# First version of a DLRM interaction and top-MLP kernel in raw Bass: gathers, per-sample Gram matrices, pair packing, three dense layers

A Trainium2 kernel in raw Bass, reviewed for correctness before it was run.

## The reference

~~~python
import numpy as np
import jax
import jax.numpy as jnp
def _softmax(x, axis=-1):
    return jax.nn.softmax(x, axis=axis)
def _gelu(x):
    return jax.nn.gelu(x, approximate=True)
def _silu(x):
    return jax.nn.silu(x)
def _sigmoid(x):
    return jax.nn.sigmoid(x)
def _layernorm(x, axis=-1, eps=1e-05):
    m = jnp.mean(x, axis=axis, keepdims=True)
    v = jnp.var(x, axis=axis, keepdims=True)
    return (x - m) / jnp.sqrt(v + eps)
def _scatter_add(tgt, idx, src, axis=0):
    return tgt.at[idx].add(src)
def _segment_sum(src, seg, n):
    return jax.ops.segment_sum(src, seg, n)
kernel_name = 'mk_dlrm_tower_d1_rec_r8_1f0086'
def setup_inputs(seed: int=0):
    np.random.seed(seed)
    _w = jnp.asarray
    def _rec_inputs():
        import jax
        import jax.numpy as jnp
        _tk = jax.random.key(seed)
        ids = jnp.stack([jax.random.randint(jax.random.fold_in(_tk, 200 + f), (2048,), 0, v, jnp.int32) for f, v in enumerate([1000, 1250, 1250, 1250, 1250, 1250, 12500, 1250, 12500, 12500, 125000, 12500, 1250, 1250, 1250, 12500, 1250, 12500, 12500, 1250, 1000, 1000, 12500, 1250, 1250, 1000])], axis=1)
        tbl_0 = 0.05 * jax.random.normal(jax.random.fold_in(_tk, 500 + 0), (1000, 128), jnp.float32)
        tbl_1 = 0.05 * jax.random.normal(jax.random.fold_in(_tk, 500 + 1), (1250, 128), jnp.float32)
        tbl_2 = 0.05 * jax.random.normal(jax.random.fold_in(_tk, 500 + 2), (1250, 128), jnp.float32)
        tbl_3 = 0.05 * jax.random.normal(jax.random.fold_in(_tk, 500 + 3), (1250, 128), jnp.float32)
        tbl_4 = 0.05 * jax.random.normal(jax.random.fold_in(_tk, 500 + 4), (1250, 128), jnp.float32)
        tbl_5 = 0.05 * jax.random.normal(jax.random.fold_in(_tk, 500 + 5), (1250, 128), jnp.float32)
        tbl_6 = 0.05 * jax.random.normal(jax.random.fold_in(_tk, 500 + 6), (12500, 128), jnp.float32)
        tbl_7 = 0.05 * jax.random.normal(jax.random.fold_in(_tk, 500 + 7), (1250, 128), jnp.float32)
        tbl_8 = 0.05 * jax.random.normal(jax.random.fold_in(_tk, 500 + 8), (12500, 128), jnp.float32)
        tbl_9 = 0.05 * jax.random.normal(jax.random.fold_in(_tk, 500 + 9), (12500, 128), jnp.float32)
        tbl_10 = 0.05 * jax.random.normal(jax.random.fold_in(_tk, 500 + 10), (125000, 128), jnp.float32)
        tbl_11 = 0.05 * jax.random.normal(jax.random.fold_in(_tk, 500 + 11), (12500, 128), jnp.float32)
        tbl_12 = 0.05 * jax.random.normal(jax.random.fold_in(_tk, 500 + 12), (1250, 128), jnp.float32)
        tbl_13 = 0.05 * jax.random.normal(jax.random.fold_in(_tk, 500 + 13), (1250, 128), jnp.float32)
        tbl_14 = 0.05 * jax.random.normal(jax.random.fold_in(_tk, 500 + 14), (1250, 128), jnp.float32)
        tbl_15 = 0.05 * jax.random.normal(jax.random.fold_in(_tk, 500 + 15), (12500, 128), jnp.float32)
        tbl_16 = 0.05 * jax.random.normal(jax.random.fold_in(_tk, 500 + 16), (1250, 128), jnp.float32)
        tbl_17 = 0.05 * jax.random.normal(jax.random.fold_in(_tk, 500 + 17), (12500, 128), jnp.float32)
        tbl_18 = 0.05 * jax.random.normal(jax.random.fold_in(_tk, 500 + 18), (12500, 128), jnp.float32)
        tbl_19 = 0.05 * jax.random.normal(jax.random.fold_in(_tk, 500 + 19), (1250, 128), jnp.float32)
        tbl_20 = 0.05 * jax.random.normal(jax.random.fold_in(_tk, 500 + 20), (1000, 128), jnp.float32)
        tbl_21 = 0.05 * jax.random.normal(jax.random.fold_in(_tk, 500 + 21), (1000, 128), jnp.float32)
        tbl_22 = 0.05 * jax.random.normal(jax.random.fold_in(_tk, 500 + 22), (12500, 128), jnp.float32)
        tbl_23 = 0.05 * jax.random.normal(jax.random.fold_in(_tk, 500 + 23), (1250, 128), jnp.float32)
        tbl_24 = 0.05 * jax.random.normal(jax.random.fold_in(_tk, 500 + 24), (1250, 128), jnp.float32)
        tbl_25 = 0.05 * jax.random.normal(jax.random.fold_in(_tk, 500 + 25), (1000, 128), jnp.float32)
        _rk = jax.random.fold_in(_tk, 7)
        r_bottom_output = -0.000520686 + 1.00062 * jax.random.normal(jax.random.fold_in(_rk, 101), (2048, 128), jnp.float32)
        W_top1 = 0.0456912 * jax.random.normal(jax.random.fold_in(_tk, 801), (479, 512), jnp.float32)
        W_top2 = 0.0441942 * jax.random.normal(jax.random.fold_in(_tk, 802), (512, 256), jnp.float32)
        W_top3 = 0.0625 * jax.random.normal(jax.random.fold_in(_tk, 803), (256, 1), jnp.float32)
        b_top1 = jnp.zeros((512,), jnp.float32)
        b_top2 = jnp.zeros((256,), jnp.float32)
        return (r_bottom_output, ids, tbl_0, tbl_1, tbl_2, tbl_3, tbl_4, tbl_5, tbl_6, tbl_7, tbl_8, tbl_9, tbl_10, tbl_11, tbl_12, tbl_13, tbl_14, tbl_15, tbl_16, tbl_17, tbl_18, tbl_19, tbl_20, tbl_21, tbl_22, tbl_23, tbl_24, tbl_25, W_top1, b_top1, W_top2, b_top2, W_top3)
    r_bottom_output, ids, tbl_0, tbl_1, tbl_2, tbl_3, tbl_4, tbl_5, tbl_6, tbl_7, tbl_8, tbl_9, tbl_10, tbl_11, tbl_12, tbl_13, tbl_14, tbl_15, tbl_16, tbl_17, tbl_18, tbl_19, tbl_20, tbl_21, tbl_22, tbl_23, tbl_24, tbl_25, W_top1, b_top1, W_top2, b_top2, W_top3 = _rec_inputs()
    def _L0_rec_setup():
        import jax, jax.numpy as jnp
        import numpy as np
        NUM_FEATURES = 27
        _TRIU_I, _TRIU_J = np.triu_indices(NUM_FEATURES, k=1)
        key = jax.random.key(seed)
        k1, k2 = jax.random.split(key)
        bottom_output = jax.random.normal(k1, (2048, 128), dtype=jnp.float32)
        embeddings = jax.random.normal(k2, (2048, 26, 128), dtype=jnp.float32)
        return {'bottom_output': bottom_output, 'embeddings': embeddings}
    _L0_rec_all = _L0_rec_setup()
    _L0_rec_in = {k: v for k, v in _L0_rec_all.items() if k in ()}
    del _L0_rec_all
    return {'r_bottom_output': r_bottom_output, 'ids': ids, 'tbl_0': tbl_0, 'tbl_1': tbl_1, 'tbl_2': tbl_2, 'tbl_3': tbl_3, 'tbl_4': tbl_4, 'tbl_5': tbl_5, 'tbl_6': tbl_6, 'tbl_7': tbl_7, 'tbl_8': tbl_8, 'tbl_9': tbl_9, 'tbl_10': tbl_10, 'tbl_11': tbl_11, 'tbl_12': tbl_12, 'tbl_13': tbl_13, 'tbl_14': tbl_14, 'tbl_15': tbl_15, 'tbl_16': tbl_16, 'tbl_17': tbl_17, 'tbl_18': tbl_18, 'tbl_19': tbl_19, 'tbl_20': tbl_20, 'tbl_21': tbl_21, 'tbl_22': tbl_22, 'tbl_23': tbl_23, 'tbl_24': tbl_24, 'tbl_25': tbl_25, 'W_top1': W_top1, 'b_top1': b_top1, 'W_top2': W_top2, 'b_top2': b_top2, 'W_top3': W_top3}
def reference(r_bottom_output, ids, tbl_0, tbl_1, tbl_2, tbl_3, tbl_4, tbl_5, tbl_6, tbl_7, tbl_8, tbl_9, tbl_10, tbl_11, tbl_12, tbl_13, tbl_14, tbl_15, tbl_16, tbl_17, tbl_18, tbl_19, tbl_20, tbl_21, tbl_22, tbl_23, tbl_24, tbl_25, W_top1, b_top1, W_top2, b_top2, W_top3):
    import jax
    import jax.numpy as jnp
    def _L0_rec_ref(bottom_output, embeddings):
        import jax, jax.numpy as jnp
        import numpy as np
        NUM_FEATURES = 27
        _TRIU_I, _TRIU_J = np.triu_indices(NUM_FEATURES, k=1)
        all_emb = jnp.concatenate([bottom_output[:, None, :], embeddings], axis=1)
        gram = jnp.einsum('bfd,bgd->bfg', all_emb, all_emb)
        return gram[:, _TRIU_I, _TRIU_J]
    e = jnp.stack([tbl_0[ids[:, 0]], tbl_1[ids[:, 1]], tbl_2[ids[:, 2]], tbl_3[ids[:, 3]], tbl_4[ids[:, 4]], tbl_5[ids[:, 5]], tbl_6[ids[:, 6]], tbl_7[ids[:, 7]], tbl_8[ids[:, 8]], tbl_9[ids[:, 9]], tbl_10[ids[:, 10]], tbl_11[ids[:, 11]], tbl_12[ids[:, 12]], tbl_13[ids[:, 13]], tbl_14[ids[:, 14]], tbl_15[ids[:, 15]], tbl_16[ids[:, 16]], tbl_17[ids[:, 17]], tbl_18[ids[:, 18]], tbl_19[ids[:, 19]], tbl_20[ids[:, 20]], tbl_21[ids[:, 21]], tbl_22[ids[:, 22]], tbl_23[ids[:, 23]], tbl_24[ids[:, 24]], tbl_25[ids[:, 25]]], axis=1)
    z = _L0_rec_ref(r_bottom_output, e)
    z = z.reshape(z.shape[0], -1)
    h = jnp.concatenate([z, r_bottom_output], axis=1)
    h = jnp.maximum(h @ W_top1 + b_top1, 0.0)
    h = jnp.maximum(h @ W_top2 + b_top2, 0.0)
    y = h @ W_top3
    return y
_drawn_inputs = setup_inputs
def setup_inputs(seed=0):
    import zlib
    import numpy as np
    out = dict(_drawn_inputs(seed))
    spreads = {'b_top1': (0.0, 0.1), 'b_top2': (0.0, 0.1)}
    factors = {}
    for name, (base, spread) in spreads.items():
        noise = np.random.default_rng([zlib.crc32(name.encode()), seed]).standard_normal(out[name].shape)
        drawn = base * np.exp(spread * noise) if base else spread * noise
        out[name] = jnp.asarray(drawn.astype(out[name].dtype))
    for name, factor in factors.items():
        out[name] = (out[name] * factor).astype(out[name].dtype)
    return out
~~~

## The kernel

A first version; none has passed the check yet.

The kernel computes the DLRM tower for 2048 samples in eight steps of two 128-sample tiles. GpSimd gathers 26 embedding rows per sample. TensorE transposes every feature and forms one 27x27 Gram matrix per sample, four samples side by side in the four partition quadrants, and a VectorE 32x32 block transpose brings samples back onto partitions. A cyclic layout (feature g against the next 13) lets one skewed copy pack all 351 pairs, with the rows of `W_top1` permuted on the host to match. The first step is peeled, the others run in hardware loops, and hand-written semaphores order everything.

~~~python
import concourse.bass as bass
from concourse import mybir
from contextlib import ExitStack
BATCH = 2048
D = 128
N_TABLES = 26
N_FEAT = N_TABLES + 1
P = 128
TILES = BATCH // P
PAIR = 2
STEPS = TILES // PAIR
MB = PAIR * P
GROUP = 4
GROUPS = -(-N_FEAT // GROUP)
FPAD = GROUPS * GROUP
QUAD = 32
HALF = N_FEAT // 2
ROWS_PER_K = 9
KT = N_FEAT // ROWS_PER_K
KP = ROWS_PER_K * HALF
TROW = N_FEAT + HALF
H1, H2 = 512, 256
NT1, NT2 = H1 // P, H2 // P
def group_features(j):
    return range(j * GROUP, min((j + 1) * GROUP, N_FEAT))
def group_tables(j):
    return [f - 1 for f in group_features(j) if f > 0]
def dlrm_tower(nc, bottom, ids, tables, w1_pairs, w1_bottom, b1, w2, b2, w3, y):
    fp32 = mybir.dt.float32
    ACT = mybir.ActivationFunctionType
    ALU = mybir.AluOpType
    ctx = ExitStack()
    with ctx:
        def sb(name, shape, dt=fp32):
            return ctx.enter_context(nc.sbuf_tensor(name, shape, dt))
        def ps(name, shape):
            return ctx.enter_context(nc.psum_tensor(name, shape, fp32))
        def sem(name):
            return ctx.enter_context(nc.semaphore(name))
        ids_sb = sb("ids_sb", [P, PAIR, N_TABLES], mybir.dt.uint32)
        emb = sb("emb", [P, PAIR, N_FEAT, D])
        embT = sb("embT", [D, PAIR, P, FPAD])
        gramT = sb("gramT", [P, PAIR, N_FEAT + 1, TROW])
        pairs = sb("pairs", [P, PAIR, KT * KP])
        pairsT = sb("pairsT", [KP, KT, PAIR, P])
        w1z_sb = sb("w1z_sb", [KP, KT, H1])
        w1b_sb = sb("w1b_sb", [D, H1])
        w2_sb = sb("w2_sb", [P, NT1, H2])
        w3_sb = sb("w3_sb", [P, NT2])
        b1_sb = sb("b1_sb", [P, NT1])
        b2_sb = sb("b2_sb", [P, NT2])
        h1_sb = sb("h1_sb", [P, NT1, MB])
        h2_sb = sb("h2_sb", [P, NT2, MB])
        y_sb = sb("y_sb", [1, STEPS, MB])
        ident = sb("ident", [P, P])
        tr_ps = [ps(f"tr_ps{i}", [D, GROUP, P]) for i in range(2)]
        gram_ps = ps("gram_ps", [P, QUAD, QUAD])
        pairs_ps = ps("pairs_ps", [KP, 4, P])
        mlp_ps = [ps(f"mlp_ps{i}", [P, 512]) for i in range(2)]
        s_ids = [sem(f"ids_loaded_{s}") for s in range(PAIR)]
        s_bot = [sem(f"bottom_loaded_{s}") for s in range(PAIR)]
        s_w = sem("weights_loaded")
        s_id0 = sem("ident_zeroed")
        s_ident = sem("ident_ready")
        s_gz = sem("gram_psum_zeroed")
        s_emb = [[sem(f"gathered_{s}_{j}") for j in range(GROUPS)] for s in range(PAIR)]
        s_tr = sem("group_transposed")
        s_evA = sem("embT_by_act")
        s_evV = sem("embT_by_dve")
        s_gram = sem("gram_done")
        s_gT = sem("gram_transposed")
        s_wrap = sem("gram_wrapped")
        s_pack = sem("pairs_packed")
        s_pt = sem("pairs_transposed")
        s_pev = sem("pairsT_ready")
        s_m1 = sem("h1_products")
        s_h1 = sem("h1_ready")
        s_m2 = sem("h2_products")
        s_h2 = sem("h2_ready")
        s_m3 = sem("y_product")
        s_y = sem("y_ready")
        s_out = sem("y_stored")
        n_odd = GROUPS // 2
        n_even = GROUPS - n_odd
        block = ctx.enter_context(nc.Block())
        @block.sync
        def _(sp):
            def load_tile(step, slot):
                t = step * PAIR + slot
                sp.dma_start(ids_sb[:, slot, :], ids[:, bass.ds(t, 1), :].rearrange("p t f -> p (t f)")).then_inc(s_ids[slot], 16)
                sp.dma_start(emb[:, slot, 0, :], bottom[bass.ds(t * P, P), :]).then_inc(s_bot[slot], 16)
            for slot in range(PAIR):
                load_tile(0, slot)
            sp.dma_start(w1z_sb[:, :, :], w1_pairs.rearrange("(k p) n -> p k n", p=KP)).then_inc(s_w, 16)
            sp.dma_start(w1b_sb[:, :], w1_bottom).then_inc(s_w, 16)
            sp.dma_start(w2_sb[:, :, :], w2.rearrange("(k p) n -> p k n", p=P)).then_inc(s_w, 16)
            sp.dma_start(w3_sb[:, :], w3).then_inc(s_w, 16)
            sp.dma_start(b1_sb[:, :], b1).then_inc(s_w, 16)
            sp.dma_start(b2_sb[:, :], b2).then_inc(s_w, 16)
            with sp.Fori(1, STEPS) as step:
                for slot in range(PAIR):
                    sp.wait_ge(s_tr, GROUPS * (PAIR * (step - 1) + slot + 1))
                    load_tile(step, slot)
            sp.wait_ge(s_y, STEPS)
            sp.dma_start(y.rearrange("b o -> o b"), y_sb[:, :, :].rearrange("o s m -> o (s m)")).then_inc(s_out, 16)
            sp.wait_ge(s_out, 16)
        @block.gpsimd
        def _(pool):
            pool.memset(ident[:, :], 0.0).then_inc(s_id0, 1)
            pool.wait_ge(s_id0, 1)
            pool.affine_select(out=ident[:, :], in_=ident[:, :], compare_op=ALU.not_equal, fill=1.0,
                               base=0, pattern=[[-1, P]], channel_multiplier=1).then_inc(s_ident, 1)
            def gather(step, slot, wait):
                pool.wait_ge(s_ids[slot], 16 * (step + 1))
                for j in range(GROUPS):
                    if wait:
                        pool.wait_ge(s_tr, GROUPS * PAIR * (step - 1) + GROUPS * slot + j + 1)
                        pool.nop(nofuse=True)
                    for f in group_tables(j):
                        pool.indirect_dma_start(
                            out=emb[:, slot, f + 1, :], out_offset=None, in_=tables[f],
                            in_offset=bass.IndirectOffsetOnAxis(
                                ap=ids_sb[:, slot, f:f + 1], axis=0),
                        ).then_inc(s_emb[slot][j], 16)
            for slot in range(PAIR):
                gather(0, slot, False)
            with pool.Fori(1, STEPS) as step:
                for slot in range(PAIR):
                    gather(step, slot, True)
        @block.tensor
        def _(pe):
            def tile(step, slot, first):
                t = step * PAIR + slot
                for j in range(GROUPS):
                    feats = group_features(j)
                    pe.wait_ge(s_emb[slot][j], 16 * len(group_tables(j)) * (step + 1))
                    if j == 0:
                        pe.wait_ge(s_bot[slot], 16 * (step + 1))
                    bank = tr_ps[j % 2]
                    if j >= 2:
                        pe.wait_ge(*((s_evA, t * n_odd + (j - 1) // 2) if j % 2 else (s_evV, t * n_even + j // 2)))
                    for i, f in enumerate(feats):
                        last = pe.transpose(bank[:, i, :], emb[:, slot, f, :], ident[:, :])
                    last.then_inc(s_tr, 1)
                pe.wait_ge(s_evA, (t + 1) * n_odd)
                pe.wait_ge(s_evV, (t + 1) * n_even)
                if first:
                    pe.wait_ge(s_gz, 1)
                for q in range(QUAD):
                    for s in range(P // QUAD):
                        e = embT[:, slot, s * QUAD + q, 0:N_FEAT]
                        last = pe.matmul(gram_ps[s * QUAD:s * QUAD + N_FEAT, q, 0:N_FEAT], e, e,
                                         start=True, stop=True)
                last.then_inc(s_gram, 1)
                pe.wait_ge(s_pack, t + 1)
                if not first:
                    pe.wait_ge(s_pev, t)
                for k in range(KT):
                    last = pe.transpose(pairs_ps[:, k, :], pairs[:, slot, k * KP:(k + 1) * KP], ident[:, :])
                last.then_inc(s_pt, 1)
            def mlp(step, first):
                for n in range(NT1):
                    bank = mlp_ps[n % 2]
                    if n >= 2:
                        pe.wait_ge(s_h1, step * NT1 + n - 1)
                    elif n == 0 and not first:
                        pe.wait_ge(s_h2, step * NT2)
                        pe.wait_ge(s_y, step)
                    if n == 0:
                        pe.wait_ge(s_pev, (step + 1) * PAIR)
                    out = bank[:, 0:MB]
                    for k in range(KT):
                        pe.matmul(out, w1z_sb[:, k, n * P:(n + 1) * P],
                                  pairsT[:, k, :, :].rearrange("p s b -> p (s b)"), start=(k == 0), stop=False)
                    pe.matmul(out, w1b_sb[:, n * P:(n + 1) * P], embT[:, :, :, 0],
                              start=False, stop=True).then_inc(s_m1, 1)
                pe.wait_ge(s_h1, (step + 1) * NT1)
                for n in range(NT2):
                    for k in range(NT1):
                        last = pe.matmul(mlp_ps[n][:, 0:MB], w2_sb[:, k, n * P:(n + 1) * P], h1_sb[:, k, :],
                                         start=(k == 0), stop=(k == NT1 - 1))
                    last.then_inc(s_m2, 1)
                pe.wait_ge(s_h2, (step + 1) * NT2)
                for k in range(NT2):
                    last = pe.matmul(mlp_ps[0][0:1, 0:MB], w3_sb[:, k:k + 1], h2_sb[:, k, :],
                                     start=(k == 0), stop=(k == NT2 - 1))
                last.then_inc(s_m3, 1)
            pe.wait_ge(s_ident, 1)
            pe.wait_ge(s_w, 16 * 6)
            for slot in range(PAIR):
                tile(0, slot, slot == 0)
            mlp(0, True)
            with pe.Fori(1, STEPS) as step:
                for slot in range(PAIR):
                    tile(step, slot, False)
                mlp(step, False)
        def copy_group(copy, eng, s_done, step, slot, j):
            eng.wait_ge(s_tr, (step * PAIR + slot) * GROUPS + j + 1)
            n = len(group_features(j))
            copy(embT[:, slot, :, j * GROUP:j * GROUP + n],
                 tr_ps[j % 2][:, 0:n, :].rearrange("p f b -> p b f")).then_inc(s_done, 1)
        @block.scalar
        def _(act):
            def step_of(step, first):
                for slot in range(PAIR):
                    for j in range(1, GROUPS, 2):
                        copy_group(nc.scalar.copy, act, s_evA, step, slot, j)
                    t = step * PAIR + slot
                    act.wait_ge(s_gT, t + 1)
                    nc.scalar.copy(gramT[:, slot, HALF + 1:N_FEAT, N_FEAT:TROW],
                                   gramT[:, slot, HALF + 1:N_FEAT, 0:HALF]).then_inc(s_wrap, 1)
                    act.wait_ge(s_wrap, t + 1)
                    skew = gramT[:, slot, :, :].rearrange("p g f -> p (g f)")[:, 1:1 + N_FEAT * (TROW + 1)]
                    nc.scalar.copy(pairs[:, slot, :].rearrange("p (g c) -> p g c", c=HALF),
                                   skew.rearrange("p (g c) -> p g c", c=TROW + 1)[:, :, 0:HALF]).then_inc(s_pack, 1)
                for n in range(NT1):
                    act.wait_ge(s_m1, step * NT1 + n + 1)
                    nc.scalar.activation(h1_sb[:, n, :], mlp_ps[n % 2][:, 0:MB], ACT.Relu,
                                         bias=b1_sb[:, n:n + 1]).then_inc(s_h1, 1)
                for n in range(NT2):
                    act.wait_ge(s_m2, step * NT2 + n + 1)
                    if n == 0 and not first:
                        act.wait_ge(s_m3, step)
                    nc.scalar.activation(h2_sb[:, n, :], mlp_ps[n][:, 0:MB], ACT.Relu,
                                         bias=b2_sb[:, n:n + 1]).then_inc(s_h2, 1)
            act.wait_ge(s_w, 16 * 6)
            step_of(0, True)
            with act.Fori(1, STEPS) as step:
                step_of(step, False)
        @block.vector
        def _(dve):
            def step_of(step, first):
                for slot in range(PAIR):
                    t = step * PAIR + slot
                    for j in range(0, GROUPS, 2):
                        copy_group(nc.vector.tensor_copy, dve, s_evV, step, slot, j)
                    dve.wait_ge(s_gram, t + 1)
                    nc.vector.transpose(gramT[:, slot, 0:N_FEAT, 0:QUAD],
                                        gram_ps[:, :, 0:N_FEAT].rearrange("p q g -> p g q")).then_inc(s_gT, 1)
                    dve.wait_ge(s_pt, t + 1)
                    nc.vector.tensor_copy(pairsT[:, :, slot, :], pairs_ps[:, 0:KT, :]).then_inc(s_pev, 1)
                dve.wait_ge(s_m3, step + 1)
                nc.vector.tensor_copy(y_sb[:, bass.ds(step, 1), :].rearrange("o s m -> o (s m)"), mlp_ps[0][0:1, 0:MB]).then_inc(s_y, 1)
            nc.vector.memset(gram_ps[:, :, :], 0.0).then_inc(s_gz, 1)
            step_of(0, True)
            with dve.Fori(1, STEPS) as step:
                step_of(step, False)
def kernel(**inputs):
    import numpy as np
    import concourse.bacc as bacc
    from concourse import mybir as mb
    from concourse.bass_utils import run_bass_kernel_spmd as run
    nc = bacc.Bacc("TRN2", target_bir_lowering=False, num_devices=1)
    arrays = {}
    def dram_in(name, a):
        a = np.ascontiguousarray(a)
        arrays[name] = a
        return nc.dram_tensor(name, a.shape, mb.dt.from_np(a.dtype), kind="ExternalInput").ap()
    n_pairs = N_FEAT * HALF
    first_pair = {}
    for i, pair in enumerate(zip(*np.triu_indices(N_FEAT, k=1))):
        first_pair[tuple(int(v) for v in pair)] = i
    order = np.array([first_pair[tuple(sorted((g, (g + 1 + c) % N_FEAT)))] for g in range(N_FEAT) for c in range(HALF)])
    w1 = np.asarray(inputs["W_top1"])
    ids = np.asarray(inputs["ids"]).view(np.uint32).reshape(TILES, P, N_TABLES).transpose(1, 0, 2)
    args = [
        dram_in("bottom", inputs["r_bottom_output"]),
        dram_in("ids", ids),
        [dram_in(f"tbl_{f}", inputs[f"tbl_{f}"]) for f in range(N_TABLES)],
        dram_in("w1_pairs", w1[order]),
        dram_in("w1_bottom", w1[n_pairs:]),
        dram_in("b1", np.asarray(inputs["b_top1"]).reshape(NT1, P).T),
        dram_in("w2", inputs["W_top2"]),
        dram_in("b2", np.asarray(inputs["b_top2"]).reshape(NT2, P).T),
        dram_in("w3", np.asarray(inputs["W_top3"]).reshape(NT2, P).T),
    ]
    y = nc.dram_tensor("y", (BATCH, 1), mb.dt.float32, kind="ExternalOutput").ap()
    dlrm_tower(nc, *args, y)
    r = run(nc, [arrays], core_ids=[0])
    return r.results[0]["y"]
~~~

## The check

The check is the build for the chip, then a run in the instruction-level simulator with its race detector on. The run must end, and the outputs must be finite and agree with the reference within bounds. The ways it can end:

A. it passes
B. a data race: two accesses to the same memory (SBUF, PSUM or DRAM) that nothing orders, a PSUM bank conflict among them
C. a semaphore race: a wait that different increments can meet, or an increment or clear that is not ordered with a wait and can change what the wait sees
D. deadlock or hang: instructions wait on each other for ever, whether the build finds the cycle, the simulator stops, or the run times out
E. NaN or inf turns up in an output or on the way
F. wrong values: finite, but they differ from the reference by more than the check allows
G. a read of memory that was never written or still holds another tile's data, or an access out of bounds
H. the build refuses the kernel: no space, an operand or instruction that the hardware rules do not allow, or a check of the builder such as low-precision accumulation
I. the chip stops the program with an error

## The review, before the run

Constants: GROUPS=7, with 4 even and 3 odd groups per tile; KT=3, KP=117, TROW=40, STEPS=8.

**Space.** The PSUM tensors take 1+1+2+1+1+1 = 7 of 8 banks, each a whole number of banks. SBUF use is about 100 KB per partition.

**Loads and gathers.**
- Tables per group are 3,4,4,4,4,4,3, which sum to 26. PE waits for `16 * len(group_tables(j)) * (step + 1)`, the full total, so gathers sharing a semaphore are harmless.
- `s_w` is likewise awaited only at its full 96.
- Overwriting `ids_sb` and feature 0 waits for all 7 transpose groups of that slot's previous tile. Those transposes follow the gathers that read the ids.
- A regather of group j waits for that group's `s_tr` count.

**tr_ps.** For j=3 and 5, PE waits for `s_evA` at 3t+1 and 3t+2. For j=2, 4 and 6 it waits for `s_evV` at 4t+1 to 4t+3. Groups 0 and 1 of the next tile are covered by the full-count waits before the Gram matmuls. DVE reads only bank 0 and ACT only bank 1.

**embT.** ACT and DVE write disjoint columns, and PE waits for both counts. The next overwrite waits on `s_tr` from transposes that PE issues after `mlp` of the previous step. PE completes in order, so the old reads are finished. Column 27 is never written and never read.

**gram_ps.** Matmuls write 27 of each quadrant's 32 partitions, and the DVE transpose reads all 32. Rows 27 to 31 come from the memset, ordered by `s_gz`. A start flag clears written-bits, not data, per the Trainium skill's "PSUM — Partial Sum Buffer", so the zeros survive. Reuse is ordered by `pe.wait_ge(s_pack, t + 1)`, since ACT packs only after `s_gT`.

**Wrap and skew.** Row g starts at 1+41g = 40g+(g+1) and takes 13 columns.
- For g≤13 the last column is at most 26.
- For g≥14, columns 27 to 39 come from the wrap copy, ordered by `act.wait_ge(s_wrap, t + 1)`.
- The slice ends at 1108 of 1120.
- The host `order` uses the same (g, c) sequence, and 9·13=117 matches the K split.
- `gramT` and `pairs` are rewritten two tiles later, behind `s_gram`.

**pairs_ps and pairsT.** PE waits for `s_pev` ≥ t before rewriting. DVE rewrites `pairsT` only after `s_pt`, which follows the previous MLP on PE.

**mlp_ps.** n=2 and 3 wait for `s_h1` at 4·step+1 and 4·step+2. Layer 2 waits for all four activations, and the y product waits for both `s_h2`. The next step's n=0 waits for `s_h2` and `s_y`. No two engines share a bank at once.

**Deadlock.** All engines follow slot 0, slot 1, MLP in the same order. SP's first in-loop wait, `s_tr` ≥ 7, is met by the peeled step.

**Numerics.** Everything is fp32. Row slices, bias layout and output order (step, slot, sample) agree with the reference.

**Least trusted places.** These concern what the builder accepts, not the ordering.
- `gram_ps[s * QUAD:s * QUAD + N_FEAT, q, 0:N_FEAT]` puts an fp32 matmul output at partition 96 with no explicit tile position. The skill's "TensorE: Matmul & The Clock Gate" lists 96 as a legal column tile, but automatic derivation is not shown.
- `nc.vector.transpose` gets 3-D operands [128, 27, 32], with a strided PSUM input. Each innermost run is one 32x32 block, so the meaning is right if 3-D is accepted.
- `embT[:, :, :, 0]` is a 3-D moving operand against a 2-D output of 256 columns. The element counts agree.
- Many waits take loop-variable expressions, which cost registers.

Of these, the Gram output and its block transpose deserve the least trust.

Chances: A 0.60, B 0.07, C 0.03, D 0.03, E 0.01, F 0.05, G 0.03, H 0.17, I 0.01.

Forecast: A

## The result

The version passed the check.

## Why

The check passed, so the build accepted the operands, the race detector found nothing, and the outputs were within bounds. No run with a line left out is shown. The orderings below are therefore read from the code, and every slip named is not run.

**Gram banks.** Each matmul writes 27 of a quadrant's 32 partitions, and the DVE transpose reads all 32. Rows 27 to 31 hold zeros from `nc.vector.memset(gram_ps[:, :, :], 0.0)`, ordered before the first matmul by `pe.wait_ge(s_gz, 1)`. Each product is one matmul with `start=True, stop=True`, so clearing written-bits across a bank costs nothing: no sum stays open.

Those rows become columns 27 to 31 of `gramT`. In rows 14 to 26 the wrap copy replaces them, and in rows 0 to 13 the skew stops at column 26. Without the memset the transpose would read PSUM never written, although those values would not reach `pairs`.

**Block transpose.** Block (s, g) moves `[s*32+f, g, q]` to `[s*32+q, g, f]`. Sample `s * QUAD + q` therefore lands on its own partition, matching the `embT` index used in the matmul. An `embT` index of `q * (P // QUAD) + s` instead would stay in bounds, permute samples and give finite wrong values.

**Wrap and skew.** Row g starts at flat offset 41g+1, which is column g+1. Row 14 takes columns 15 to 27, and column 27 must hold feature 0. The wrap copy puts it there, and `act.wait_ge(s_wrap, t + 1)` orders it before the skewed read. The host `order` uses `(g + 1 + c) % N_FEAT` with g outer, the same sequence. With c outer, the weight rows would no longer match the packed pairs.

**Reuse of Gram and pair buffers.** `pe.wait_ge(s_pack, t + 1)` does two jobs. It holds back the transposes of `pairs` until they are packed. It also keeps the next Gram matmuls behind the DVE read, because ACT packs only after `s_gT`.

**Transpose banks.** For j=2, 4, 6 PE waits for `s_evV` at 4t+1, 4t+2, 4t+3. For j=3, 5 it waits for `s_evA` at 3t+1, 3t+2. Each count is exactly the copy of group j-2. One less, and PE could write a bank while it is being copied out.

**MLP banks.** For n=2 and 3 PE waits for `s_h1` at `step * NT1 + n - 1`, that is 4·step+1 and 4·step+2. With `n - 2`, the n=2 wait would already be met by the previous step, and PE could overwrite a bank ACT still reads.

**DMA counts.** Several gathers share one `s_emb` semaphore, but PE waits for their full total. The next round starts only after the matching `s_tr` count, so no later increment can stand in for an earlier one.

**Not settled.** The pass does not show which waits are needed. Some look implied by others. `pe.wait_ge(s_pev, t)` follows a wait on `s_pack`, and that count already implies a DVE transpose issued after the earlier `pairsT` copy. Whether the check would still pass without it is not run. The error margin and the run time are not shown either.

## On a chip

No chip run is shown, so the fp32 results and the timing on silicon stay open. The ordering rests on the code's semaphores and on each engine's program order, as where PE issues the next layer 1 after the previous layer 2. The Trainium skill's "PSUM — Partial Sum Buffer" supports the untouched rows 27 to 31 and the column tiles that share a bank in different quadrants, but it does not cover this strided 32x32 block transpose out of PSUM.

## The review in hindsight

The forecast was right. It was decided by working the counts out as numbers, such as `s_evV` at 4t+1 to 4t+3, and by bounding the skew: at most column 26 for g≤13, and for g≥14 columns 27 to 39 from the wrap copy. With the memset of `gram_ps`, that answered most of the race and uninitialised-read questions. The largest doubt left, 0.17 on H, was builder acceptance, which the build's success then answered.

There is a real gap in coverage. The review never says what protects `h1_sb` and `h2_sb` when the next step rewrites them, nor the final store of `y_sb`.

All three are safe. ACT rewrites `h1_sb` after an `s_m1` count from matmuls that PE issues after the previous layer 2. `h2_sb` has `act.wait_ge(s_m3, step)`. The store follows `sp.wait_ge(s_y, STEPS)`.

The review also stops at "so the zeros survive" without noting that rows 27 to 31 never reach `pairs`.

## What to carry to other kernels

In a hand-synchronised kernel with a peeled first trip, substitute numbers into every wait and check that the count implies the last write of what is about to be read, or the last read or write of what is about to be overwritten. Where several DMAs in flight together share a semaphore, wait only for their full total, and start the next round only after that total has been waited for. For a skewed or padded layout, bound the columns each row reads and name the writer of every one. Where a matmul fills part of a quadrant and a later read takes all of it, find what initialised the rest.
